# Moving the transposes of x from the tensor engine to the vector and scalar engines, with an eight-bank product ring, resized output staging and a host-side relayout of W

A Trainium2 kernel in raw Bass, reviewed for correctness before it was run.

## The reference

~~~python
import numpy as np
import jax
import jax.numpy as jnp
def _softmax(x, axis=-1):
    return jax.nn.softmax(x, axis=axis)
def _gelu(x):
    return jax.nn.gelu(x, approximate=True)
def _silu(x):
    return jax.nn.silu(x)
def _sigmoid(x):
    return jax.nn.sigmoid(x)
def _layernorm(x, axis=-1, eps=1e-5):
    m = jnp.mean(x, axis=axis, keepdims=True)
    v = jnp.var(x, axis=axis, keepdims=True)
    return (x - m) / jnp.sqrt(v + eps)
def _scatter_add(tgt, idx, src, axis=0):
    return tgt.at[idx].add(src)
def _segment_sum(src, seg, n):
    return jax.ops.segment_sum(src, seg, n)
kernel_name = 'mk_rec_standalone_d1_rec_7aafb6'
def setup_inputs(seed: int = 0):
    np.random.seed(seed)
    _w = jnp.asarray
    def _rec_inputs():
        import jax
        import jax.numpy as jnp
        _rk = jax.random.key(seed)
        r_x = -0.000153849 + 1.00027 * jax.random.normal(jax.random.fold_in(_rk, 1), (4096, 24, 128), jnp.float32)
        return r_x
    r_x = _rec_inputs()
    def _L0_rec_setup():
        import jax, jax.numpy as jnp
        import numpy as np
        import itertools
        key = jax.random.key(seed)
        k1, k2 = jax.random.split(key)
        B, F, E = (2048, 24, 128)
        P = F * (F - 1) // 2
        x = jax.random.normal(k1, (B, F, E), dtype=jnp.float32)
        W = jax.random.normal(k2, (P, E, E), dtype=jnp.float32) * (1.0 / np.sqrt(E))
        return {'x': x, 'W': W}
    _L0_rec_all = _L0_rec_setup()
    _L0_rec_in = {k: v for k, v in _L0_rec_all.items() if k in ('W', )}
    del _L0_rec_all
    return {
        "r_x": r_x,
        "L0_rec_W": _L0_rec_in["W"],
    }
def reference(r_x, L0_rec_W):
    import jax
    import jax.numpy as jnp
    def _L0_rec_ref(x, W):
        import jax, jax.numpy as jnp
        import numpy as np
        import itertools
        F = x.shape[1]
        pairs = np.array(list(itertools.combinations(range(F), 2)), dtype=np.int32)
        pi, pj = (pairs[:, 0], pairs[:, 1])
        xi = x[:, pi, :]
        xj = x[:, pj, :]
        p = jnp.einsum('bpe,pef->bpf', xi, W) * xj
        return p
    y = _L0_rec_ref(r_x, L0_rec_W)
    return y
_drawn_inputs = setup_inputs
def setup_inputs(seed=0):
    import zlib
    import numpy as np
    out = dict(_drawn_inputs(seed))
    spreads = {}
    factors = {}
    for name, (base, spread) in spreads.items():
        noise = np.random.default_rng([zlib.crc32(name.encode()), seed]).standard_normal(out[name].shape)
        drawn = base * np.exp(spread * noise) if base else spread * noise
        out[name] = jnp.asarray(drawn.astype(out[name].dtype))
    for name, factor in factors.items():
        out[name] = (out[name] * factor).astype(out[name].dtype)
    return out
~~~

## The kernel before

This version passed the check below.

~~~python
from contextlib import ExitStack
import concourse.bass as bass
import concourse.mybir as mybir
from concourse.alu_op_type import AluOpType
F32 = mybir.dt.float32
ACT = mybir.ActivationFunctionType
P = 128
BANK = 512
UNROLL = 2
RING = 6
SEG_BANKS = 2
SLOT_PAIRS = 13
SLOTS = 5
class Plan:
    def __init__(self, fields, emb):
        per_bank = BANK // emb
        self.banks = []
        self.segments = []
        pair = 0
        for i in range(fields - 1):
            left = fields - 1 - i
            while left:
                at = len(self.banks) % RING
                n = min(left, per_bank * min(SEG_BANKS, RING - at))
                for m in range(0, n, per_bank):
                    self.banks.append((i, pair + m, min(per_bank, n - m), at + m // per_bank))
                self.segments.append((i, pair, n, at, len(self.banks)))
                pair += n
                left -= n
        assert len(self.banks) % RING == 0
        self.first_pair = [i * (2 * fields - i - 1) // 2 for i in range(fields)]
        self.parcels = []
        for s, (_, first, n, _, _) in enumerate(self.segments):
            if self.parcels and first + n - self.parcels[-1][0] <= SLOT_PAIRS:
                self.parcels[-1][1] += n
                self.parcels[-1][3] = s + 1
            else:
                self.parcels.append([first, n, s, s + 1])
        self.batches = [list(range(f, min(f + per_bank, fields - 1))) for f in range(0, fields - 1, per_bank)]
        self.pairs = pair
def pair_products(nc, x, w, out):
    rows, fields, emb = x.shape
    plan = Plan(fields, emb)
    per_bank = BANK // emb
    tiles = rows // P
    rounds = tiles // UNROLL
    n_banks, n_segs, n_parcels, n_batches = (
        len(plan.banks), len(plan.segments), len(plan.parcels), len(plan.batches))
    assert (UNROLL * n_parcels) % SLOTS == 0 and tiles % UNROLL == 0 and rounds >= 3
    batch_after = {plan.batches[b][-1] + 1: b for b in range(n_batches - 1)}
    late_after = 2
    late = n_batches - 1
    slot_uses = UNROLL * n_parcels // SLOTS
    x_v = x.rearrange("(t p) f e -> t p (f e)", p=P)
    out_v = out.rearrange("(t p) q e -> t p (q e)", p=P)
    w_v = w.rearrange("q e f -> e q f")
    ctx = ExitStack()
    with ctx:
        def sb(name, shape):
            return ctx.enter_context(nc.sbuf_tensor(name, shape, F32))
        w_sb = sb("w_sb", [P, plan.pairs, emb])
        x_sb = [sb(f"x_sb{u}", [P, fields * emb]) for u in range(UNROLL)]
        xt_sb = sb("xt_sb", [P, (fields - 1) * P])
        stage = [sb(f"stage{s}", [P, SLOT_PAIRS * emb]) for s in range(SLOTS)]
        ident = sb("ident", [P, P])
        products = ctx.enter_context(nc.psum_tensor("products", [P, RING * BANK], F32))
        turned = [ctx.enter_context(nc.psum_tensor(f"turned{k}", [P, BANK], F32)) for k in range(2)]
        sem = lambda name: ctx.enter_context(nc.semaphore(name))
        ident_zeroed = sem("ident_zeroed")
        ident_ready = sem("ident_ready")
        x_loaded = [sem(f"x_loaded{u}") for u in range(UNROLL)]
        w_loaded = [sem(f"w_loaded{i}") for i in range(fields - 1)]
        turned_ready = sem("turned_ready")
        xt_ready = sem("xt_ready")
        products_ready = sem("products_ready")
        multiplied = sem("multiplied")
        stored = [sem(f"stored{s}") for s in range(SLOTS)]
        block = ctx.enter_context(nc.Block())
        def for_all_rounds(eng, body):
            body(0, True, False)
            with eng.Fori(1, rounds - 1) as g:
                body(g, False, False)
            body(rounds - 1, False, True)
        def at_least(eng, semaphore, per_round, g, rest):
            if isinstance(g, int) and per_round * g + rest <= 0:
                return
            eng.wait_ge(semaphore, g * per_round + rest)
        @block.sync
        def _(sp):
            def load_x(g, u):
                sp.dma_start(x_sb[u][:, :], x_v[g * UNROLL + u]).then_inc(x_loaded[u], 16)
            def round_(g, first, last):
                for u in range(UNROLL):
                    if not (last and u == UNROLL - 1):
                        if u == 0:
                            at_least(sp, multiplied, UNROLL * n_segs, g, 0)
                            load_x(g, 1)
                        else:
                            at_least(sp, multiplied, UNROLL * n_segs, g, n_segs)
                            load_x(g + 1, 0)
                    for k, (pair, n, _, end) in enumerate(plan.parcels):
                        slot = (u * n_parcels + k) % SLOTS
                        at_least(sp, multiplied, UNROLL * n_segs, g, u * n_segs + end)
                        sp.dma_start(out_v[g * UNROLL + u, :, pair * emb:(pair + n) * emb],
                                     stage[slot][:, 0:n * emb]).then_inc(stored[slot], 16)
            sp.dma_start(x_sb[0][:, :], x_v[0]).then_inc(x_loaded[0], 16)
            for_all_rounds(sp, round_)
            for s in range(SLOTS):
                sp.wait_ge(stored[s], 16 * rounds * slot_uses)
        @block.gpsimd
        def _(pool):
            nc.gpsimd.memset(ident[:, :], 0.0).then_inc(ident_zeroed, 1)
            pool.wait_ge(ident_zeroed, 1)
            nc.gpsimd.affine_select(out=ident[:, :], in_=ident[:, :], compare_op=AluOpType.not_equal, fill=1.0,
                                    base=0, pattern=[[-1, P]], channel_multiplier=1).then_inc(ident_ready, 1)
        @block.scalar
        def _(act):
            for i in range(fields - 1):
                a, b = plan.first_pair[i], plan.first_pair[i + 1]
                act.dma_start(w_sb[:, a:b, :], w_v[:, a:b, :]).then_inc(w_loaded[i], 16)
            def copy_batch(g, u, b):
                n = u * n_batches + b
                at_least(act, turned_ready, UNROLL * n_batches, g, n + 1)
                a = plan.batches[b][0]
                cols = len(plan.batches[b]) * P
                nc.scalar.activation(xt_sb[:, a * P:a * P + cols], turned[n % 2][:, 0:cols],
                                     ACT.Copy).then_inc(xt_ready, 1)
            def round_(g, first, last):
                for u in range(UNROLL):
                    copy_batch(g, u, late)
                    if not (last and u == UNROLL - 1):
                        for b in range(n_batches - 1):
                            copy_batch(g + u // (UNROLL - 1), (u + 1) % UNROLL, b)
            for b in range(n_batches - 1):
                copy_batch(0, 0, b)
            for_all_rounds(act, round_)
        @block.vector
        def _(dve):
            def round_(g, first, last):
                for u in range(UNROLL):
                    at_least(dve, x_loaded[u], 16, g, 16)
                    for k, (pair0, _, start, end) in enumerate(plan.parcels):
                        use = u * n_parcels + k
                        slot = use % SLOTS
                        at_least(dve, stored[slot], 16 * slot_uses, g, 16 * (use // SLOTS))
                        for i, pair, n, bank, filled in plan.segments[start:end]:
                            at_least(dve, products_ready, UNROLL * n_banks, g, u * n_banks + filled)
                            j = i + 1 + pair - plan.first_pair[i]
                            nc.vector.tensor_tensor(
                                stage[slot][:, (pair - pair0) * emb:(pair - pair0 + n) * emb],
                                products[:, bank * BANK:bank * BANK + n * emb],
                                x_sb[u][:, j * emb:(j + n) * emb], AluOpType.mult).then_inc(multiplied, 1)
            for_all_rounds(dve, round_)
        @block.tensor
        def _(pe):
            freed_by = {c: next(s + 1 for s, seg in enumerate(plan.segments) if seg[4] > c)
                        for c in range(n_banks)}
            def turn_batch(g, u, b):
                n = u * n_batches + b
                if b == 0:
                    at_least(pe, x_loaded[u], 16, g, 16)
                at_least(pe, xt_ready, UNROLL * n_batches, g, n - 1)
                for k, f in enumerate(plan.batches[b]):
                    last_turn = nc.tensor.transpose(turned[n % 2][:, k * P:(k + 1) * P],
                                                    x_sb[u][:, f * emb:(f + 1) * emb], ident[:, :])
                last_turn.then_inc(turned_ready, 1)
            def tile_(g, u, first, last):
                waited = None
                for c, (i, pair, n, bank) in enumerate(plan.banks):
                    new_field = c == 0 or plan.banks[c - 1][0] != i
                    if new_field:
                        if i - 1 in batch_after and not (last and u == UNROLL - 1):
                            turn_batch(g + u // (UNROLL - 1), (u + 1) % UNROLL, batch_after[i - 1])
                        if i == late_after + 1:
                            turn_batch(g, u, late)
                        if i % per_bank == 0:
                            b = i // per_bank
                            at_least(pe, xt_ready, UNROLL * n_batches, g, u * n_batches + b + 1)
                        if first and u == 0:
                            pe.wait_ge(w_loaded[i], 16)
                    back = c - RING
                    need = freed_by[back] if back >= 0 else freed_by[back + n_banks] - n_segs
                    if need != waited:
                        at_least(pe, multiplied, UNROLL * n_segs, g, u * n_segs + need)
                        waited = need
                    nc.tensor.matmul(products[:, bank * BANK:bank * BANK + n * emb],
                                     xt_sb[:, i * P:(i + 1) * P], w_sb[:, pair:pair + n, :],
                                     start=True, stop=True).then_inc(products_ready, 1)
            def round_(g, first, last):
                for u in range(UNROLL):
                    tile_(g, u, first, last)
            pe.wait_ge(ident_ready, 1)
            for b in range(n_batches - 1):
                turn_batch(0, 0, b)
            for_all_rounds(pe, round_)
def kernel(r_x, L0_rec_W):
    import numpy as np
    import concourse.bacc as bacc
    from concourse import mybir
    from concourse.bass_utils import run_bass_kernel_spmd
    x = np.ascontiguousarray(r_x)
    w = np.ascontiguousarray(L0_rec_W)
    rows, fields, emb = x.shape
    nc = bacc.Bacc("TRN2", target_bir_lowering=False, num_devices=1)
    x_d = nc.dram_tensor("x_dram", x.shape, mybir.dt.float32, kind="ExternalInput").ap()
    w_d = nc.dram_tensor("w_dram", w.shape, mybir.dt.float32, kind="ExternalInput").ap()
    out_d = nc.dram_tensor("out_dram", (rows, w.shape[0], emb), mybir.dt.float32, kind="ExternalOutput").ap()
    pair_products(nc, x_d, w_d, out_d)
    r = run_bass_kernel_spmd(nc, [{"x_dram": x, "w_dram": w}], core_ids=[0])
    return r.results[0]["out_dram"]
~~~

## The change

The change takes the transposes of x off the tensor engine, so that it runs only the product matmuls and all eight PSUM banks can form the product ring. The vector engine turns 32x32 blocks of four fields at a time into `blocks`, and the scalar engine moves each block to its place in `xt_sb`. The turns for the next tile are threaded between the multiplies of the current one. W is permuted on the host so its load is contiguous, and the output staging becomes four slots of sixteen pairs.

~~~diff
--- before.py
+++ after.py
@@ -4,74 +4,78 @@
 from concourse.alu_op_type import AluOpType
 F32 = mybir.dt.float32
 ACT = mybir.ActivationFunctionType
 P = 128
+QUAD = 32
 BANK = 512
+RING = 8
+SEG_BANKS = 2
+BATCH = 4
 UNROLL = 2
-RING = 6
-SEG_BANKS = 2
-SLOT_PAIRS = 13
-SLOTS = 5
+SLOT_PAIRS = 16
+SLOTS = 4
 class Plan:
     def __init__(self, fields, emb):
         per_bank = BANK // emb
         self.banks = []
         self.segments = []
-        pair = 0
+        pair = at = 0
         for i in range(fields - 1):
             left = fields - 1 - i
             while left:
-                at = len(self.banks) % RING
                 n = min(left, per_bank * min(SEG_BANKS, RING - at))
                 for m in range(0, n, per_bank):
-                    self.banks.append((i, pair + m, min(per_bank, n - m), at + m // per_bank))
-                self.segments.append((i, pair, n, at, len(self.banks)))
+                    self.banks.append((i, pair + m, min(per_bank, n - m), at))
+                    at = (at + 1) % RING
+                self.segments.append((i, pair, n, self.banks[-1][3] - (n - 1) // per_bank, len(self.banks)))
                 pair += n
                 left -= n
-        assert len(self.banks) % RING == 0
+        self.pairs = pair
         self.first_pair = [i * (2 * fields - i - 1) // 2 for i in range(fields)]
+        self.freed_by = []
+        for c, (_, _, _, ring_bank) in enumerate(self.banks):
+            before = [b for b in range(c) if self.banks[b][3] == ring_bank]
+            old, tile_back = (before[-1], 0) if before else (
+                max(b for b in range(len(self.banks)) if self.banks[b][3] == ring_bank), len(self.segments))
+            self.freed_by.append(next(s + 1 for s, seg in enumerate(self.segments) if seg[4] > old) - tile_back)
         self.parcels = []
         for s, (_, first, n, _, _) in enumerate(self.segments):
             if self.parcels and first + n - self.parcels[-1][0] <= SLOT_PAIRS:
                 self.parcels[-1][1] += n
                 self.parcels[-1][3] = s + 1
             else:
                 self.parcels.append([first, n, s, s + 1])
-        self.batches = [list(range(f, min(f + per_bank, fields - 1))) for f in range(0, fields - 1, per_bank)]
-        self.pairs = pair
+        self.batches = [list(range(f, min(f + BATCH, fields - 1))) for f in range(0, fields - 1, BATCH)]
 def pair_products(nc, x, w, out):
     rows, fields, emb = x.shape
     plan = Plan(fields, emb)
-    per_bank = BANK // emb
     tiles = rows // P
     rounds = tiles // UNROLL
     n_banks, n_segs, n_parcels, n_batches = (
         len(plan.banks), len(plan.segments), len(plan.parcels), len(plan.batches))
-    assert (UNROLL * n_parcels) % SLOTS == 0 and tiles % UNROLL == 0 and rounds >= 3
-    batch_after = {plan.batches[b][-1] + 1: b for b in range(n_batches - 1)}
-    late_after = 2
+    assert UNROLL == 2 and emb == P and tiles % UNROLL == 0 and rounds >= 3
+    assert (UNROLL * n_parcels) % SLOTS == 0
+    slot_uses = UNROLL * n_parcels // SLOTS
     late = n_batches - 1
-    slot_uses = UNROLL * n_parcels // SLOTS
+    turn_after = {plan.batches[b][-1] + 1: [(1, b)] for b in range(late)}
+    turn_after[1] = [(0, late)]
+    first_turns = {-1: [(0, 0), (0, 1)], 0: [(0, 2), (0, 3)], 1: [(0, b) for b in range(4, n_batches)]}
     x_v = x.rearrange("(t p) f e -> t p (f e)", p=P)
     out_v = out.rearrange("(t p) q e -> t p (q e)", p=P)
-    w_v = w.rearrange("q e f -> e q f")
     ctx = ExitStack()
     with ctx:
         def sb(name, shape):
             return ctx.enter_context(nc.sbuf_tensor(name, shape, F32))
         w_sb = sb("w_sb", [P, plan.pairs, emb])
         x_sb = [sb(f"x_sb{u}", [P, fields * emb]) for u in range(UNROLL)]
-        xt_sb = sb("xt_sb", [P, (fields - 1) * P])
+        blocks = sb("blocks", [P, BATCH, emb // QUAD, QUAD])
+        xt_sb = sb("xt_sb", [P, fields - 1, P])
         stage = [sb(f"stage{s}", [P, SLOT_PAIRS * emb]) for s in range(SLOTS)]
-        ident = sb("ident", [P, P])
         products = ctx.enter_context(nc.psum_tensor("products", [P, RING * BANK], F32))
-        turned = [ctx.enter_context(nc.psum_tensor(f"turned{k}", [P, BANK], F32)) for k in range(2)]
         sem = lambda name: ctx.enter_context(nc.semaphore(name))
-        ident_zeroed = sem("ident_zeroed")
-        ident_ready = sem("ident_ready")
         x_loaded = [sem(f"x_loaded{u}") for u in range(UNROLL)]
         w_loaded = [sem(f"w_loaded{i}") for i in range(fields - 1)]
-        turned_ready = sem("turned_ready")
+        blocks_ready = sem("blocks_ready")
         xt_ready = sem("xt_ready")
         products_ready = sem("products_ready")
         multiplied = sem("multiplied")
         stored = [sem(f"stored{s}") for s in range(SLOTS)]
@@ -84,62 +88,70 @@
         def at_least(eng, semaphore, per_round, g, rest):
             if isinstance(g, int) and per_round * g + rest <= 0:
                 return
             eng.wait_ge(semaphore, g * per_round + rest)
+        def next_tile(g, u):
+            return (g, 1) if u == 0 else (g + 1, 0)
         @block.sync
         def _(sp):
-            def load_x(g, u):
-                sp.dma_start(x_sb[u][:, :], x_v[g * UNROLL + u]).then_inc(x_loaded[u], 16)
+            sp.dma_start(x_sb[0][:, :], x_v[0]).then_inc(x_loaded[0], 16)
             def round_(g, first, last):
                 for u in range(UNROLL):
                     if not (last and u == UNROLL - 1):
-                        if u == 0:
-                            at_least(sp, multiplied, UNROLL * n_segs, g, 0)
-                            load_x(g, 1)
-                        else:
-                            at_least(sp, multiplied, UNROLL * n_segs, g, n_segs)
-                            load_x(g + 1, 0)
+                        at_least(sp, multiplied, UNROLL * n_segs, g, u * n_segs)
+                        g_next, u_next = next_tile(g, u)
+                        sp.dma_start(x_sb[u_next][:, :],
+                                     x_v[g_next * UNROLL + u_next]).then_inc(x_loaded[u_next], 16)
                     for k, (pair, n, _, end) in enumerate(plan.parcels):
                         slot = (u * n_parcels + k) % SLOTS
                         at_least(sp, multiplied, UNROLL * n_segs, g, u * n_segs + end)
                         sp.dma_start(out_v[g * UNROLL + u, :, pair * emb:(pair + n) * emb],
                                      stage[slot][:, 0:n * emb]).then_inc(stored[slot], 16)
-            sp.dma_start(x_sb[0][:, :], x_v[0]).then_inc(x_loaded[0], 16)
             for_all_rounds(sp, round_)
             for s in range(SLOTS):
                 sp.wait_ge(stored[s], 16 * rounds * slot_uses)
-        @block.gpsimd
-        def _(pool):
-            nc.gpsimd.memset(ident[:, :], 0.0).then_inc(ident_zeroed, 1)
-            pool.wait_ge(ident_zeroed, 1)
-            nc.gpsimd.affine_select(out=ident[:, :], in_=ident[:, :], compare_op=AluOpType.not_equal, fill=1.0,
-                                    base=0, pattern=[[-1, P]], channel_multiplier=1).then_inc(ident_ready, 1)
         @block.scalar
         def _(act):
             for i in range(fields - 1):
                 a, b = plan.first_pair[i], plan.first_pair[i + 1]
-                act.dma_start(w_sb[:, a:b, :], w_v[:, a:b, :]).then_inc(w_loaded[i], 16)
-            def copy_batch(g, u, b):
-                n = u * n_batches + b
-                at_least(act, turned_ready, UNROLL * n_batches, g, n + 1)
-                a = plan.batches[b][0]
-                cols = len(plan.batches[b]) * P
-                nc.scalar.activation(xt_sb[:, a * P:a * P + cols], turned[n % 2][:, 0:cols],
-                                     ACT.Copy).then_inc(xt_ready, 1)
-            def round_(g, first, last):
-                for u in range(UNROLL):
-                    copy_batch(g, u, late)
+                act.dma_start(w_sb[:, a:b, :], w[:, a:b, :]).then_inc(w_loaded[i], 16)
+            def move_batch(g, u, b):
+                at_least(act, blocks_ready, UNROLL * n_batches, g, u * n_batches + b + 1)
+                a, n = plan.batches[b][0], len(plan.batches[b])
+                for rq in range(P // QUAD):
+                    for eq in range(P // QUAD):
+                        moved = nc.scalar.activation(
+                            xt_sb[eq * QUAD:(eq + 1) * QUAD, a:a + n, rq * QUAD:(rq + 1) * QUAD],
+                            blocks[rq * QUAD:(rq + 1) * QUAD, 0:n, eq, :], ACT.Copy)
+                moved.then_inc(xt_ready, 1)
+            def round_(g, first, last):
+                for u in range(UNROLL):
+                    if first and u == 0:
+                        for b in range(late):
+                            move_batch(0, 0, b)
+                    move_batch(g, u, late)
                     if not (last and u == UNROLL - 1):
-                        for b in range(n_batches - 1):
-                            copy_batch(g + u // (UNROLL - 1), (u + 1) % UNROLL, b)
-            for b in range(n_batches - 1):
-                copy_batch(0, 0, b)
+                        for b in range(late):
+                            move_batch(*next_tile(g, u), b)
             for_all_rounds(act, round_)
         @block.vector
         def _(dve):
-            def round_(g, first, last):
-                for u in range(UNROLL):
+            def turn_batch(g, u, b):
+                if b == 0:
                     at_least(dve, x_loaded[u], 16, g, 16)
+                at_least(dve, xt_ready, UNROLL * n_batches, g, u * n_batches + b)
+                a, n = plan.batches[b][0], len(plan.batches[b])
+                nc.vector.transpose(blocks[:, 0:n, :, :].rearrange("p k c s -> p (k c s)"),
+                                    x_sb[u][:, a * emb:(a + n) * emb]).then_inc(blocks_ready, 1)
+            def turns(after, g, u, first, last):
+                for ahead, b in (first_turns if first and u == 0 and after in first_turns else turn_after).get(after, ()):
+                    if not ahead:
+                        turn_batch(g, u, b)
+                    elif not (last and u == UNROLL - 1):
+                        turn_batch(*next_tile(g, u), b)
+            def round_(g, first, last):
+                for u in range(UNROLL):
+                    turns(-1, g, u, first, last)
                     for k, (pair0, _, start, end) in enumerate(plan.parcels):
                         use = u * n_parcels + k
                         slot = use % SLOTS
                         at_least(dve, stored[slot], 16 * slot_uses, g, 16 * (use // SLOTS))
@@ -149,62 +161,41 @@
                             nc.vector.tensor_tensor(
                                 stage[slot][:, (pair - pair0) * emb:(pair - pair0 + n) * emb],
                                 products[:, bank * BANK:bank * BANK + n * emb],
                                 x_sb[u][:, j * emb:(j + n) * emb], AluOpType.mult).then_inc(multiplied, 1)
+                            if pair + n == plan.first_pair[i + 1]:
+                                turns(i, g, u, first, last)
             for_all_rounds(dve, round_)
         @block.tensor
         def _(pe):
-            freed_by = {c: next(s + 1 for s, seg in enumerate(plan.segments) if seg[4] > c)
-                        for c in range(n_banks)}
-            def turn_batch(g, u, b):
-                n = u * n_batches + b
-                if b == 0:
-                    at_least(pe, x_loaded[u], 16, g, 16)
-                at_least(pe, xt_ready, UNROLL * n_batches, g, n - 1)
-                for k, f in enumerate(plan.batches[b]):
-                    last_turn = nc.tensor.transpose(turned[n % 2][:, k * P:(k + 1) * P],
-                                                    x_sb[u][:, f * emb:(f + 1) * emb], ident[:, :])
-                last_turn.then_inc(turned_ready, 1)
-            def tile_(g, u, first, last):
-                waited = None
-                for c, (i, pair, n, bank) in enumerate(plan.banks):
-                    new_field = c == 0 or plan.banks[c - 1][0] != i
-                    if new_field:
-                        if i - 1 in batch_after and not (last and u == UNROLL - 1):
-                            turn_batch(g + u // (UNROLL - 1), (u + 1) % UNROLL, batch_after[i - 1])
-                        if i == late_after + 1:
-                            turn_batch(g, u, late)
-                        if i % per_bank == 0:
-                            b = i // per_bank
-                            at_least(pe, xt_ready, UNROLL * n_batches, g, u * n_batches + b + 1)
-                        if first and u == 0:
-                            pe.wait_ge(w_loaded[i], 16)
-                    back = c - RING
-                    need = freed_by[back] if back >= 0 else freed_by[back + n_banks] - n_segs
-                    if need != waited:
-                        at_least(pe, multiplied, UNROLL * n_segs, g, u * n_segs + need)
-                        waited = need
-                    nc.tensor.matmul(products[:, bank * BANK:bank * BANK + n * emb],
-                                     xt_sb[:, i * P:(i + 1) * P], w_sb[:, pair:pair + n, :],
-                                     start=True, stop=True).then_inc(products_ready, 1)
-            def round_(g, first, last):
-                for u in range(UNROLL):
-                    tile_(g, u, first, last)
-            pe.wait_ge(ident_ready, 1)
-            for b in range(n_batches - 1):
-                turn_batch(0, 0, b)
+            def round_(g, first, last):
+                for u in range(UNROLL):
+                    waited = None
+                    for c, (i, pair, n, bank) in enumerate(plan.banks):
+                        if pair == plan.first_pair[i]:
+                            for b, batch in enumerate(plan.batches):
+                                if batch[0] == i:
+                                    at_least(pe, xt_ready, UNROLL * n_batches, g, u * n_batches + b + 1)
+                            if first and u == 0:
+                                pe.wait_ge(w_loaded[i], 16)
+                        if plan.freed_by[c] != waited:
+                            waited = plan.freed_by[c]
+                            at_least(pe, multiplied, UNROLL * n_segs, g, u * n_segs + waited)
+                        nc.tensor.matmul(products[:, bank * BANK:bank * BANK + n * emb],
+                                         xt_sb[:, i, :], w_sb[:, pair:pair + n, :],
+                                         start=True, stop=True).then_inc(products_ready, 1)
             for_all_rounds(pe, round_)
 def kernel(r_x, L0_rec_W):
     import numpy as np
     import concourse.bacc as bacc
     from concourse import mybir
     from concourse.bass_utils import run_bass_kernel_spmd
     x = np.ascontiguousarray(r_x)
-    w = np.ascontiguousarray(L0_rec_W)
+    w = np.ascontiguousarray(np.transpose(L0_rec_W, (1, 0, 2)))
     rows, fields, emb = x.shape
     nc = bacc.Bacc("TRN2", target_bir_lowering=False, num_devices=1)
     x_d = nc.dram_tensor("x_dram", x.shape, mybir.dt.float32, kind="ExternalInput").ap()
     w_d = nc.dram_tensor("w_dram", w.shape, mybir.dt.float32, kind="ExternalInput").ap()
-    out_d = nc.dram_tensor("out_dram", (rows, w.shape[0], emb), mybir.dt.float32, kind="ExternalOutput").ap()
+    out_d = nc.dram_tensor("out_dram", (rows, w.shape[1], emb), mybir.dt.float32, kind="ExternalOutput").ap()
     pair_products(nc, x_d, w_d, out_d)
     r = run_bass_kernel_spmd(nc, [{"x_dram": x, "w_dram": w}], core_ids=[0])
     return r.results[0]["out_dram"]
~~~

## The check

The check is the build for the chip, then a run in the instruction-level simulator with its race detector on. The run must end, and the outputs must be finite and agree with the reference within bounds. The ways it can end:

A. it passes
B. a data race: two accesses to the same memory (SBUF, PSUM or DRAM) that nothing orders, a PSUM bank conflict among them
C. a semaphore race: a wait that different increments can meet, or an increment or clear that is not ordered with a wait and can change what the wait sees
D. deadlock or hang: instructions wait on each other for ever, whether the build finds the cycle, the simulator stops, or the run times out
E. NaN or inf turns up in an output or on the way
F. wrong values: finite, but they differ from the reference by more than the check allows
G. a read of memory that was never written or still holds another tile's data, or an access out of bounds
H. the build refuses the kernel: no space, an operand or instruction that the hardware rules do not allow, or a check of the builder such as low-precision accumulation
I. the chip stops the program with an error

## The review, before the run

**Plan by hand (24 fields, emb 128).** There are 276 pairs, 78 banks, 45 segments, 20 parcels and 6 batches (five of 4 fields, one of 3).
- The greedy parcels are 16, 15, 14, 16, 13, 16, 15, 16, 10, 9, 16, 15, 14, 13, 12, 11, 14, 13, 13, 15, which sum to 276. None exceeds `SLOT_PAIRS = 16`.
- `(UNROLL * n_parcels) % SLOTS` is 40 % 4 = 0, and `slot_uses` is 10.

**Product ring.** 78 % 8 = 6, and each tile restarts at bank 0, so the old modular rule no longer holds.
- `freed_by` searches for the last earlier use of the same ring bank. Banks 0–5 at a tile start look back to entries 72–77, and banks 6 and 7 to entries 70 and 71.
- The values for c = 0..7 are -4, -4, -3, -2, -1, 0, -5, -5, and c = 8 gives 1. The step down at c = 6 is harmless, because `multiplied` never falls.
- Segments never wrap (`RING - at`), and each bank belongs to one segment. The DVE read and the next PE write of a bank are therefore ordered.

**`blocks`.** DVE writes it and ACT reads it.
- RAW: ACT waits for `blocks_ready` at index + 1.
- WAR: `at_least(dve, xt_ready, UNROLL * n_batches, g, u * n_batches + b)` requires every earlier batch to have been moved.
- Both engines walk the same sequence: tile 0 batches 0–5, tile 1 batches 0–4, tile 1 late, and so on. In the first tile `first_turns` replaces `turn_after` at field 1 and includes the late batch, so nothing is turned twice or skipped.

**`xt_sb` reuse.** This is the main new hazard, because PE program order no longer protects it.
- The next tile's batch b is turned only after the last segment of field `batches[b][-1] + 1` is multiplied. DVE waited on `products_ready` for that field, so PE has finished with the batch's fields.
- The late batch (fields 20–22) is turned after field 1 of its own tile, when the previous tile's matmuls are all done.
- PE waits on `xt_ready` at each batch's first field.

**Single increment after 16 ACT copies.** `moved.then_inc(xt_ready, 1)` relies on ACT finishing in order. The Trainium skill's PSUM page calls the ScalarE queue strict FIFO. The old kernel used the same shape on PE with `last_turn.then_inc`.

**`x_sb`.** DVE waits for `x_loaded[u]` at batch 0, before any multiply of that tile. SP reloads after 45 more `multiplied`, and the tile's transposes come earlier on DVE. The initial load plus one per round gives 16(g+1)+16 for tile (g+1, 0), which matches the wait.

**`stage`.** The slot wait is 160g + 16*(use // 4), with one store in flight per semaphore.

**Deadlock.** DVE waits for ACT's move of an earlier batch, and ACT waits only for an earlier DVE turn. The x load for the next tile is issued before the current tile's stores. PE needs late batches at field 20, and DVE provides them at field 1. No cycle appears. On the last tile all three engines skip look-ahead.

**Layout.** The turn gives `blocks[32rq+e, k, eq, r] = x[32rq+r, a+k, 32eq+e]`. The move puts this at `xt_sb[32eq+e, a+k, 32rq+r]`, a true transpose. Starts are multiples of 32, and all 16 blocks are written. Host W is now `[e, q, f]`, and `out_d` uses `w.shape[1]`.

**Space.** SBUF takes 141312 + 24576 + 2048 + 11776 + 32768 = 212480 bytes per partition. The old version used 211456. PSUM uses exactly 8 banks.

**Numerics.** Everything stays fp32, with one start/stop matmul per bank.

**Least trust.** The tight SBUF total comes first, then the builder accepting an fp32 `nc.vector.transpose` over `[128, 512]` as independent 32x32 blocks. The skill's vector-engine page describes exactly that block behaviour.

A 83%, B 4%, C 1%, D 2%, E 1%, F 3%, G 1%, H 5%, I 0%

Forecast: A

## The result

The version passed the check.

## Why

Everything below is read from the code and counted by hand. The run shows only that the version passed. No run with a part left out is shown, so every "would have" below is not run.

**Product ring.** The plan has 78 banks, and 78 % 8 = 6. Each tile restarts at ring bank 0, so at the start of a tile distance-by-`RING` no longer finds the previous user of a bank. `freed_by` searches by ring bank instead: `before = [b for b in range(c) if self.banks[b][3] == ring_bank]`. For c = 0 the last user in the previous tile is entry 72, segment 40, so the wait is 41 - 45 = -4. The old `back = c - RING` form would have picked entry 70, which is ring bank 6, and waited for -5. PE could then overwrite bank 0 before segment 40 was multiplied.

**`blocks`.** This is a single buffer, where the old `turned` had two. The old wait was `n - 1`. The new one is `at_least(dve, xt_ready, UNROLL * n_batches, g, u * n_batches + b)`, which demands that every earlier batch has been moved. Carrying over the `- 1` would let the vector engine overwrite blocks that the scalar engine is still reading.

**`xt_sb`.** PE no longer issues the transposes, so its program order does not protect this buffer.
- The next tile's batch b is turned after field `plan.batches[b][-1] + 1`, that is, after fields 4, 8, 12, 16 and 20.
- By then the vector engine has waited on `products_ready` for that field's last bank, so PE has finished the batch's fields.
- There is one field of slack: turning after field 3 would still be safe, and turning after field 2 would not.
- The late batch, fields 20–22, is turned after field 1 of its own tile. The previous tile's products have all been consumed by then.

**Same sequence on both engines.** The first tile turns (0,1), (2,3), (4,5) through `first_turns`. After that come batches 0–4 of the next tile, then its late batch. `move_batch` follows the same order, and both engines skip the look-ahead on the last tile. `blocks_ready` and `xt_ready` each grow by 6 per tile. One extra or missing batch on either side could stall the chain or let a wait pass early.

**x loads.** Tile (g+1, 0) needs 16(g+1) + 16, which is the initial load plus g + 1 reloads. `sp.dma_start` for the next tile comes before the current tile's stores in code, and its wait asks only for the previous tile's multiplies. The turns at field 4 therefore cannot be waiting on something that waits for them.

**Stage slots.** The 20 parcels hold at most 16 pairs, 40 % 4 = 0 and `slot_uses` is 10. The wait, `16 * slot_uses` per earlier round plus `16 * (use // SLOTS)`, counts exactly the earlier stores of that slot.

**Layout.** The transpose leaves x[32rq+r, field, 32eq+e] at `blocks[32rq+e, k, eq, r]`. The move swaps rq and eq into the output's partition and column. Leaving that swap out would put the off-diagonal blocks in the wrong place and give finite, wrong products.

**Space.** The SBUF tensors take 212480 bytes per partition. The pass shows that this fits, but not by how much. PSUM is used in full, all eight banks.

The pass does not settle how close any wait came to mattering, nor whether the change is faster.

## On a chip

`xt_ready` is raised only by the last of sixteen scalar-engine moves. The Trainium skill's PSUM page gives that engine a strict FIFO queue, and its ScalarE page says back-to-back ACTIVATEs overlap by about 93 ns, so it remains open on a chip whether every earlier move's write has landed by then. Nothing shown times an fp32 vector transpose or runs these moves between partition quadrants on a chip.

## The review in hindsight

The forecast was right. The deciding step was treating `xt_sb` as "the main new hazard, because PE program order no longer protects it" and then closing it through the `products_ready` wait that precedes each turn that reuses the buffer. Working out the `freed_by` values for c = 0..8 did the same for the ring. A recount gives the same 78 banks, 45 segments, 20 parcels and 212480 bytes.

One step is thinner than its wording. "`moved.then_inc(xt_ready, 1)` relies on ACT finishing in order" is answered with a FIFO queue, which speaks of issue order rather than of when overlapping writes land. The comparison with `last_turn.then_inc` is a comparison with PE, for which the TensorE page does state ordered completion. This did not affect the simulator result.

The review also did not set the old wait `n - 1` beside the new `u * n_batches + b`. That comparison is a quick check that the move from two buffers to one was carried through.

## What to carry to other kernels

When work moves from one engine to another, list every buffer that the old engine's program order protected and find the semaphore that now does the job. When a ring size or buffer count changes, recompute each "previous user" by actual bank or slot: where each tile restarts at the first bank, a fixed distance back across the tile boundary lands on the same bank only if the number of uses per tile is a multiple of the ring. When two buffers become one, check that the reuse wait grew by exactly one step. Where two engines follow separately written schedules, write out both sequences, including the first and last tile.
